# A change to a kernel

A Trainium2 kernel in raw Bass for eight cores. Each change is traced through the code before it is run; then its result is given, and at the end why.

## The inputs

From the reference program:

~~~python
kernel_name = 'mk_seq_postln_d1_jaxref_r8_28b925'
_drawn_inputs = setup_inputs
def setup_inputs(seed: int=0):
    np.random.seed(seed)
    _w = jnp.asarray
    def _L0_attn_setup():
        import math
        import jax, jax.numpy as jnp
        import numpy as np
        B, T, C, H = (8, 128, 128, 16)
        HD = C // H
        key = jax.random.key(seed)
        ks = jax.random.split(key, 7)
        return {'x': jax.random.normal(ks[0], (B, T, C), dtype=jnp.float32), 'Wattn': jax.random.normal(ks[1], (C, 3 * C), dtype=jnp.float32) * 0.02, 'battn': jax.random.normal(ks[2], (3 * C,), dtype=jnp.float32) * 0.02, 'Wproj': jax.random.normal(ks[3], (C, C), dtype=jnp.float32) * 0.02, 'bproj': jax.random.normal(ks[4], (C,), dtype=jnp.float32) * 0.02, 'embk': jax.random.normal(ks[5], (T, HD), dtype=jnp.float32) * 0.02, 'embv': jax.random.normal(ks[6], (T, HD), dtype=jnp.float32) * 0.02}
    _L0_attn_in = _L0_attn_setup()
    def _L0_ffn_setup():
        import jax, jax.numpy as jnp
        import numpy as np
        B, S, H, I, E_ROUTED, TOP_K = (8, 256, 128, 256, 8, 2)
        def _expert(x, Wg, Wu, Wd):
            return jax.nn.silu(x @ Wg.T) * (x @ Wu.T) @ Wd.T
        key = jax.random.key(seed)
        ks = jax.random.split(key, 9)
        s = 0.02
        return {'x': jax.random.normal(ks[0], (B, S, H), dtype=jnp.float32), 'Wg_s': jax.random.normal(ks[1], (I, H), dtype=jnp.float32) * s, 'Wu_s': jax.random.normal(ks[2], (I, H), dtype=jnp.float32) * s, 'Wd_s': jax.random.normal(ks[3], (H, I), dtype=jnp.float32) * s, 'Wg': jax.random.normal(ks[4], (E_ROUTED, I, H), dtype=jnp.float32) * s, 'Wu': jax.random.normal(ks[5], (E_ROUTED, I, H), dtype=jnp.float32) * s, 'Wd': jax.random.normal(ks[6], (E_ROUTED, H, I), dtype=jnp.float32) * s, 'Wr': jax.random.normal(ks[7], (E_ROUTED, H), dtype=jnp.float32) * s, 'rb': jnp.zeros((E_ROUTED,), dtype=jnp.float32)}
    _L0_ffn_in = _L0_ffn_setup()
    _d = {'L0_attn_x': _L0_attn_in['x'], 'L0_attn_Wattn': _L0_attn_in['Wattn'], 'L0_attn_battn': _L0_attn_in['battn'], 'L0_attn_Wproj': _L0_attn_in['Wproj'], 'L0_attn_bproj': _L0_attn_in['bproj'], 'L0_attn_embk': _L0_attn_in['embk'], 'L0_attn_embv': _L0_attn_in['embv'], 'L0_ffn_Wg_s': _L0_ffn_in['Wg_s'], 'L0_ffn_Wu_s': _L0_ffn_in['Wu_s'], 'L0_ffn_Wd_s': _L0_ffn_in['Wd_s'], 'L0_ffn_Wg': _L0_ffn_in['Wg'], 'L0_ffn_Wu': _L0_ffn_in['Wu'], 'L0_ffn_Wd': _L0_ffn_in['Wd'], 'L0_ffn_Wr': _L0_ffn_in['Wr'], 'L0_ffn_rb': _L0_ffn_in['rb']}
    _x0 = _d['L0_attn_x']
    _d['L0_attn_x'] = jax.random.normal(jax.random.fold_in(jax.random.key(seed), 1), (16, 256, 128), dtype=_x0.dtype)
    del _x0
    return _d
def setup_inputs(seed=0):
    import zlib
    import numpy as np
    out = dict(_drawn_inputs(seed))
    spreads = {'L0_ffn_rb': (0.0, 0.8)}
    factors = {'L0_attn_Wattn': 7.242,
     'L0_attn_battn': 8.0,
     'L0_attn_Wproj': 6.179,
     'L0_attn_bproj': 2.747,
     'L0_attn_embk': 8.0,
     'L0_attn_embv': 8.0,
     'L0_ffn_Wg_s': 6.703,
     'L0_ffn_Wu_s': 6.509,
     'L0_ffn_Wd_s': 6.449,
     'L0_ffn_Wg': 8.0,
     'L0_ffn_Wu': 8.0,
     'L0_ffn_Wd': 8.0,
     'L0_ffn_Wr': 8.0}
    for name, (base, spread) in spreads.items():
        noise = np.random.default_rng([zlib.crc32(name.encode()), seed]).standard_normal(out[name].shape)
        drawn = base * np.exp(spread * noise) if base else spread * noise
        out[name] = jnp.asarray(drawn.astype(out[name].dtype))
    for name, factor in factors.items():
        out[name] = (out[name] * factor).astype(out[name].dtype)
    return out
~~~

## The kernel

This version passes the check below. Parts that the changes do not touch are left out, as marked.

~~~python
from contextlib import ExitStack
import concourse.bass as bass
from concourse import mybir
ALU = mybir.AluOpType
ACT = mybir.ActivationFunctionType
AX = mybir.AxisListType
F32 = mybir.dt.float32
F16 = mybir.dt.float16
BF16 = mybir.dt.bfloat16
I32 = mybir.dt.int32
CORES = 8
P = 128
EPS = 1e-5
H = 16
# ... lines 15 to 22 left out
        self.half, self.root, self.prod, self.square = (work[:, i, :] for i in range(4))
# ... lines 24 to 28 left out
def layer_norm_step(nc, dve, chain, base, src, src_ready, w, step):
# ... lines 30 to 48 left out
    elif step == 6:
        nc.vector.scalar_tensor_tensor(out=w.square, in0=w.square, scalar=-5.0 / 3.0, in1=w.square, op0=ALU.add,
                                       op1=ALU.mult).then_inc(chain, 1)
    elif step == 7:
        for to in (w.root, w.prod):
            nc.vector.scalar_tensor_tensor(out=to, in0=w.square, scalar=1.25, in1=to, op0=ALU.add,
                                           op1=ALU.mult).then_inc(chain, 1)
    elif step == 8:
        nc.vector.tensor_tensor(w.square, w.prod, w.root, ALU.mult).then_inc(chain, 1)
        nc.vector.tensor_scalar(w.half, w.root, -1.5 ** 3, None, ALU.mult).then_inc(chain, 1)
    elif step == 9:
        nc.vector.scalar_tensor_tensor(out=w.root, in0=w.square, scalar=-2.0 / 3.0, in1=w.half, op0=ALU.add,
                                       op1=ALU.mult).then_inc(chain, 1)
def layer_norm_apply(nc, dve, root_ready, value, dst, src, w, done):
    dve.wait_ge(root_ready, value)
    for i in range(w.rows):
        nc.vector.tensor_scalar(dst[:, i, :], src[:, i, :], w.mean_var[:, i, 0:1], w.root[:, i:i + 1], ALU.subtract,
                                ALU.mult).then_inc(done, 1)
def attention_and_experts(nc, x, first, Wkv, xT1, bv, Wp, bp, ekrows, evrows, Wup, Wdn, WrT, rb,
                          ident_in, masks_in, quad_mask_in, seld_in, causal_in, tri_in, out):
    B, T, C = x.shape
    D = C // H
    REL = T - P
    G = T // 8
    PAIRS = G // 2
    SCALE = 1.0 / float(D) ** 0.5
    QUADS = H // 4
    E1, I = Wup.shape[2], Wup.shape[3]
    E = E1 - 1
    TILES = B * T // P
    CH = T // P
# ... lines 80 to 86 stand in the diff
    assert B == 2 and C == P and T == 2 * P and D == 8 and I == 2 * P
    ctx = ExitStack()
    with ctx:
        def sem(name):
            return ctx.enter_context(nc.semaphore(name))
        def sb(name, shape, dt):
            return ctx.enter_context(nc.sbuf_tensor(name, shape, dt))
        xTh = sb("xTh", [P, TILES * P], F16)
        xTl = sb("xTl", [P, TILES * P], F16)
        wuph = sb("wuph", [P, 2, E1, I], F16)
        wupl = sb("wupl", [P, 2, E1, I], F16)
        wdnh = sb("wdnh", [P, E1, 2, C], F16)
        wdnl = sb("wdnl", [P, E1, 2, C], F16)
# ... lines 100 to 102 left out
        tri = sb("tri", [P, E, E], F32)
        ident = sb("ident", [P, P], F32)
        wp = sb("wp", [P, C], F32)
        yT1 = [sb(f"yT1_{n}", [P, T], F32) for n in range(B)]
        sums = [sb(f"sums{n}", [P, G], F32) for n in range(B)]
        sums_turned = [sb(f"sums_turned{n}", [G, P], F32) for n in range(B)]
        rden = [sb(f"rden{n}", [P, T], F32) for n in range(B)]
        yT2 = [sb(f"yT2_{n}", [P, T], F32) for n in range(B)]
        xpb = [sb(f"xpb{n}", [P, 2, C], F32) for n in range(B)]
        ln = [LayerNorm(sb, f"ln{n}", CH) for n in range(B)]
        ln2 = [LayerNorm(sb, f"ln2_{c}", CH) for c in range(B)]
        eps_col = sb("eps_col", [P, 1], F32)
        std = sb("std", [P, CH], F32)
        root_warm = sb("root_warm", [P, 1], F32)
        silu_warm = sb("silu_warm", [P, 1], F32)
# ... lines 118 to 125 stand in the diff
        wr32 = sb("wr32", [P, E], F32)
        first_in = sb("first_in", [P, T + C + 2], F32)
        wkv = sb("wkv", [P, 2 * C], F32)
# ... lines 129 to 142 left out
        evw = sb("evw", [P, 2, 16, 8, D], F32)
# ... lines 144 to 147 left out
        quads = sb("quads", [P, QUADS * (G * 32 + 2 * T)], F16)
        q_quad = quads[:, 0:QUADS * G * 32].rearrange("p (q g c) -> p q g c", q=QUADS, g=G)
        q_spread, k_spread = (quads[:, at:at + QUADS * T].rearrange("p (q t) -> p q t", q=QUADS)
                              for at in (QUADS * G * 32, QUADS * (G * 32 + T)))
        q2rep = [sb("q2rep0", [P, H, T // 2], F16), sb("q2rep1", [P, H, T], F16)]
        q2 = [sb(f"q2_{m}", [P, G, P], F16) for m in range(B)]
        ks = [sb(f"ks{m}", [P, 2, T], F16) for m in range(B)]
        v1 = [sb(f"v1_{m}", [P, 2, H, 32], F32) for m in range(B)]
        nmax = sb("nmax", [P, G], F32)
# ... lines 157 to 166 stand in the diff
        by_unit = qbd[:, :, :, :].rearrange("p a g c -> p (a g c)").bitcast(F32)
        acc = [by_unit[:, TOK * c:TOK * (c + 1)].rearrange("p (i c) -> p i c", i=CH) for c in range(0, 2)]
        res = [by_unit[:, TOK * c:TOK * (c + 1)].rearrange("p (i c) -> p i c", i=CH) for c in range(2, 4)]
        sg = [by_unit[:, TOK * i:TOK * (i + 1)] for i in range(4, 4 + HELD)]
        hid = [by_unit[:, TOK * i:TOK * (i + 1)] for i in range(4 + HELD, 4 + 2 * HELD)]
        hidh, hidl = ([quads[:, TOK * i:TOK * (i + 1)] for i in range(at, at + KEPT)] for at in (0, KEPT))
        SEL = TB + [XB]
        GU, DB = TB + S[0:2], S[2:4]
        rows = XB[:, 0:2 * C].rearrange("p (i c) -> p i c", i=2)
        LG = XB[:, T:T + TILES * E]
        qd = [nc.dram_tensor(f"qd{m}", [2, D, H, (T // 2, T)[m]], F16, kind="Internal").ap() for m in range(B)]
# ... lines 178 to 192 stand in the diff
        bv_in = sem("bv_in")
        bp_in = sem("bp_in")
        masks_ready = sem("masks_ready")
        quad_mask_ready = sem("quad_mask_ready")
        seld_ready = sem("seld_ready")
        causal_ready = sem("causal_ready")
        ident_ready = sem("ident_ready")
# ... lines 200 to 208 stand in the diff
        v_rest_ready = sem("v_rest_ready")
        nmax_ready = sem("nmax_ready")
# ... lines 211 to 216 stand in the diff
        k_ready = sem("k_ready")
        qhi_done = sem("qhi_done")
        qlo_done = sem("qlo_done")
# ... lines 220 to 239 left out
        tr_out_a = sem("tr_out_by_scalar")
        tr_out_v = sem("tr_out_by_vector")
        y_ready = sem("y_ready")
# ... lines 243 to 249 stand in the diff
        y1_back = [sem("y1_back0"), sem("y1_back1")]
        y2_back = [sem("y2_back0"), sem("y2_back1")]
        ln_chain = sem("ln_chain")
# ... lines 253 to 255 left out
        ysum_done = sem("ysum_done")
        yT_done = sem("yT_done")
        xpb_done = sem("xpb_done")
        proj_ready = sem("proj_ready")
        xturn_ready = sem("xturn_ready")
        xh_done = sem("xh_done")
# ... lines 262 to 267 stand in the diff
        up_ready = sem("up_ready")
        silu_done = sem("silu_done")
# ... lines 270 to 285 left out
        GROUPS = [(28, 1), (28, 0), (24, 1), (24, 0), (20, 1), (20, 0), (0, 0), (16, 1), (16, 0), (4, 0), (12, 0),
                  (8, 0)]
        SLOT = [[4, 5, 6, 7, 8, 9, 10, 11, 12, 13, None, None], [3, 4, 5, 6, 8, 9, 10, 11, 12, 13, None, None]]
        NG = len(GROUPS)
        PT1_LAST = 7
        BY_DVE = [[2, 4, 7, 9], [1, 3, 4, 5, 7, 9, 10]]
        BY_ACT = [[i for i in range(NG) if i not in by_dve] for by_dve in BY_DVE]
# ... lines 293 to 300 left out
        def y_bank(i, n):
            if i < 2:
                return bank(i, n)
            return bank(2 + i % 2, n) if n else TB[i % 2]
# ... lines 305 to 311 left out
        def group_out_wait(eng, n, g):
            done, by = (tr_out_a, BY_ACT) if g in BY_ACT[n] else (tr_out_v, BY_DVE)
            eng.wait_ge(done, sum(map(len, by[:n])) + count(g, by[n]))
# ... lines 315 to 334 left out
        def _(sp):
# ... lines 336 to 340 left out
            def spread_q(m):
                sp.wait_ge(q_spill[m], 32)
                src = qd[m].rearrange("a d h t -> (a d) (h t)")
                sp.dma_start(q2rep[m][:, :, :].rearrange("p h t -> p (h t)"),
                             src.unsqueeze(1).broadcast_to([2 * D, 8, src.shape[1]])).then_inc(q2rep_in[m], 16)
            def spill_quads(i, part_done, src, spilled):
                sp.wait_ge(*part_done)
                sp.dma_start(qk_by_channel[i].rearrange("a c t -> c a t"), src[:, :, :]).then_inc(spilled, 16)
# ... lines 349 to 357 left out
            def back_y1(n):
                sp.wait_ge(y1_spill[n], 16)
                sp.dma_start(yT1[n][:, :], by_channel(n)).then_inc(y1_back[n], 16)
# ... lines 361 to 364 left out
            def spread_rden(n):
                sp.wait_ge(rden_spill[n], 16)
                sp.dma_start(rden[n][:, :], rdend[n].unsqueeze(0).broadcast_to([D, H, T])).then_inc(y1_back[n], 16)
            def spill_y2(n):
                y_out_wait(sp, n, 2)
                y_out_wait(sp, n, 3)
                for quad in range(4):
                    at = slice(32 * quad, 32 * quad + 32)
# ... lines 373 to 382 stand in the diff
            sp.dma_start(masks[:, :, :].rearrange("p a s -> p (a s)"), masks_in).then_inc(masks_ready, 16)
            sp.dma_start(wkv[:, :], Wkv).then_inc(wkv_in, 16)
# ... lines 385 to 399 left out
            sp.dma_start(evw[:, :, :, :, :].rearrange("p b j r d -> p (b j r d)"), evrows).then_inc(ev_in, 16)
# ... lines 401 to 406 left out
            sp.dma_start(tri[:, :, :].rearrange("p a b -> p (a b)"), tri_in).then_inc(router_in, 16)
# ... lines 408 to 420 left out
            for c in range(B):
                sp.wait_ge(fin_done, (c + 1) * CH)
                sp.dma_start(o[:, c * CH:c * CH + CH, :], res[c][:, :, :]).then_inc(stored, 16)
            sp.wait_ge(stored, 16 * B)
        @block.gpsimd
        def _(pool):
            for base, width in ((0, P), (PB[G // 2], 2 * P)):
                by_group = prob[:, base:base + G // 2 * width].rearrange("p (g w) -> p g w", w=width)
                for part in range(2):
                    g = part * G // 4
                    nc.gpsimd.memset(by_group[:, g:g + G // 4, width - P + 8 * g + 16:width], 0.0).then_inc(prob_zeroed, 1)
            def residual(n):
# ... lines 433 to 478 stand in the diff
                                        ALU.subtract).then_inc(lo_done, 1)
            for n in range(B * UNITS):
                low(n)
        @block.tensor
        def _(pe):
            def keep_warm(times):
                for _ in range(times):
# ... lines 486 to 492 left out
            def project_v(m, bank_):
                for i in range(2):
                    last = nc.tensor.matmul(bank_[:, C * i:C * i + C], xTb[m][:, P * i:P * i + P], wv, start=True,
                                            stop=True)
                last.then_inc(v_ready, 1)
            def select(s):
# ... lines 499 to 502 left out
                for a in range(2):
                    pe.wait_ge((qbdh_v, qbdl_v)[a], min(s, 2) + 1)
                    last = nc.tensor.matmul(SEL[s][64 * a:64 * a + 64, :], seld[:, :],
# ... lines 506 to 522 left out
            def scores(n, o):
# ... lines 524 to 546 left out
                else:
                    for a in range(2):
                        for quad in range(QUADS):
                            at = slice(32 * quad, 32 * quad + 32)
                            nc.tensor.matmul(bank(o, n)[at, 256 * a:256 * a + W2], q_quad[:, quad, 2 * j + a, :],
                                             k_spread[:, quad, 0:W2], start=(a == 0), stop=False,
                                             skip_group_check=True, tile_position=(0, 32 * quad))
# ... lines 554 to 556 left out
                for a in range(2):
# ... lines 558 to 561 left out
                    nc.tensor.matmul(out_[:, s0:W2], qr, ekh[:, off + s0:off + W2], start=False, stop=False,
                                     skip_group_check=True)
                    nc.tensor.matmul(out_[:, s0:W2], qr, ekl[:, off + s0:off + W2], start=False, stop=False,
                                     skip_group_check=True)
                nc.tensor.matmul(bank(o, n)[:, :].rearrange("p (a w) -> p a w", a=2)[:, :, W2 - 16:W2],
                                 causal_sel[:, 0:P], causal_sel[:, P:P + 32].rearrange("p (a s) -> p a s", a=2),
                                 start=False, stop=True, skip_group_check=True).then_inc(score_ready, 1)
            def turn(n, i):
                g0, blk = GROUPS[i]
                done = 1 + max(ORDER.index(g0 // 2), ORDER.index(g0 // 2 + 1))
                pe.wait_ge(exp_done, n * PAIRS + done)
                if i >= 3:
                    group_out_wait(pe, n, i - 3)
# ... lines 575 to 578 left out
                for j in range(4):
                    at = PB[g0 + j] + P * blk
                    last = nc.tensor.transpose(TB[i % 3][:, P * j:P * j + P], prob[:, at:at + P], ident[:, :])
                last.then_inc(tr_ready, 1)
            def content(n, i, blk):
                if blk == 1:
                    group_out_wait(pe, n, PT1_LAST)
                    pe.wait_ge(exp_done, n * PAIRS + 13 + i)
                else:
                    group_out_wait(pe, n, BY_ACT[n][-1])
                    group_out_wait(pe, n, BY_DVE[n][-1])
                src = (pt1 if blk else pt0)[:, :].rearrange("p (g h t) -> p g h t", h=H, t=8)
                for jj in range(2):
                    for hq in range(4):
                        h = 4 * (2 * i + jj) + hq
                        o = bank(i, n)[32 * hq:32 * hq + 32, T * jj + P * blk:T * jj + T]
                        last = nc.tensor.matmul(o, v1[n][:, blk, h, :], src[:, :, h, :],
                                                start=(jj == 0 and blk == 1), stop=(blk == 0),
# ... lines 597 to 622 stand in the diff
            def project_out(n):
                if n == 0:
                    pe.wait_ge(v_done, 2)
# ... lines 626 to 629 left out
                pe.wait_ge(yT_done, n + 1)
                for i in range(2):
                    last = nc.tensor.matmul(XB[:, C * i:C * i + C], yT1[n][:, P * i:P * i + P], wp[:, :], start=(i == 0),
                                            stop=True, skip_group_check=True)
                last.then_inc(proj_ready, 1)
            def turn_rows(n):
                pe.wait_ge(x1_done, 2 * n + 2)
                for i in range(2):
                    last = nc.tensor.transpose(XB[:, P * i:P * i + P], acc[n][:, i, :], ident[:, :])
                last.then_inc(xturn_ready, 1)
# ... lines 640 to 680 left out
            turn(0, NG - 1)
# ... lines 682 to 684 left out
            content(0, 0, 0)
            content(0, 1, 0)
            turn_sums(0)
# ... lines 688 to 695 stand in the diff
                        turn(1, i)
            content(1, 0, 1)
            turn(1, NG - 2)
# ... lines 699 to 712 stand in the diff
                if u == 0:
                    pe.wait_ge(xl_done, c + 1)
                if n >= HELD:
                    pe.wait_ge(hid_done, n - HELD + 1)
                elif n == 2:
                    pe.wait_ge(sums_out, 2)
                elif n >= len(TB):
# ... lines 720 to 728 left out
            def down(n):
# ... lines 730 to 732 left out
                elif n >= 2:
                    pe.wait_ge(acc_done, (n - 1 if n < B * E1 - 1 else n - 3) * CH)
# ... lines 735 to 738 left out
                for half in range(2):
                    pe.wait_ge(hi_done, 2 * n + half + 1)
                    pe.wait_ge(lo_done, 2 * n + half + 1)
                    for i in range(CH):
                        hh, hl = (t[(2 * n + half) % KEPT][:, P * i:P * i + P] for t in (hidh, hidl))
                        o = down_bank(n)[:, P * i:P * i + P]
                        nc.tensor.matmul(o, hh, wdnh[:, e, half, :], start=(half == 0 and i == 0), stop=False,
                                         skip_group_check=True)
                        nc.tensor.matmul(o, hh, wdnl[:, e, half, :], start=False, stop=False, skip_group_check=True)
                        end = nc.tensor.matmul(o, hl, wdnh[:, e, half, :], start=False, stop=(half == 1),
                                               skip_group_check=True)
# ... lines 750 to 767 left out
        def _(act):
            def bias_q(m):
# ... lines 770 to 772 left out
                nc.scalar.activation(qs[m][:, 0, :], XB[:, 0:T], ACT.Identity, bias=bqk_col[:, 0:1]).then_inc(qhi_done, 1)
            def bias_k(m, kb):
                act.wait_ge(k_ready, m + 1)
                nc.scalar.activation(ks[m][:, 0, :], kb, ACT.Identity, bias=bks_col[:, 0:1]).then_inc(khi_done, 1)
            def exps(n, o):
                j = ORDER[o]
                act.wait_ge(max_done, n * PAIRS + o + 1)
                if n and o in (0, 12):
                    act.wait_ge(tr_ready, n * NG - (2 if o == 0 else 0))
                W2 = 16 * (j + 1)
                for a in range(2):
                    g = 2 * j + a
                    last = nc.scalar.activation(prob[:, PB[g]:PB[g] + W2], bank(o, n)[:, 256 * a:256 * a + W2],
                                                ACT.Exp, bias=nmax[:, g:g + 1], accum_out=sums[n][:, g:g + 1])
                last.then_inc(exp_done, 1)
            def turned(n, i):
                g0, blk = GROUPS[i]
                act.wait_ge(tr_ready, n * NG + i + 1)
                dst = pt1[:, P * (g0 - G // 2):P * (g0 - G // 2) + 512] if blk else pt0[:, P * g0:P * g0 + 512]
                nc.scalar.activation(dst, TB[i % 3][:, :], ACT.Copy).then_inc(tr_out_a, 1)
            def take_y(n, i):
                y_ready_wait(act, n, i)
                if i == 0:
                    if n:
                        act.wait_ge(y1_spill[n - 1], 16)
                    nc.scalar.activation(z1[:, 0:2, :], bank(0, n)[:, :], ACT.Copy).then_inc(y_out_a, 1)
                else:
# ... lines 800 to 808 stand in the diff
                nc.scalar.activation(sums_turned[n][:, :], TB[2][0:G, 0:P], ACT.Copy).then_inc(sums_out, 1)
            def rows_hi(n):
                act.wait_ge(xturn_ready, n + 1)
                nc.scalar.activation(xTh[:, n * T:n * T + T], XB[:, 0:T], ACT.Copy).then_inc(xh_done, 1)
# ... lines 813 to 819 stand in the diff
            bias_q(0)
            act.wait_ge(bks_ready, 1)
# ... lines 822 to 825 left out
            for n in range(B):
# ... lines 827 to 870 left out
        def _(dve):
# ... lines 872 to 893 left out
            def quads(first_quad):
                dve.wait_ge(q_spread_in, 4 * 16)
                dve.wait_ge(quad_mask_ready, 16)
                for quad in range(first_quad, first_quad + 2):
                    nc.vector.tensor_tensor(*by_quad_head(quad), ALU.mult).then_inc(quad_v, 1)
            def q_by_token(m, p):
                dve.wait_ge(q2rep_in[m], 16)
                nc.vector.tensor_tensor(*by_token(m, p), ALU.mult).then_inc(q2_done, 1)
            def take_selected(s):
                g = G - 4 * (s + 1)
                dve.wait_ge(sel_ready, s + 1)
                nc.vector.tensor_tensor(q2[0][:, g:g + 4, :], SEL[s][:, :].rearrange("p (g c) -> p g c", g=4),
                                        masks[:, 1, :].unsqueeze(1).broadcast_to([P, 4, P]), ALU.mult).then_inc(sel_done, 1)
            def maxima(n, o):
# ... lines 908 to 910 left out
                nc.vector.tensor_reduce(nmax[:, 2 * j:2 * j + 2],
                                        bank(o, n)[:, :].rearrange("p (a w) -> p a w", a=2)[:, :, 0:W2],
                                        AX.X, ALU.max, negate=True).then_inc(max_done, 1)
            def turned(n, i):
                g0, blk = GROUPS[i]
                dve.wait_ge(tr_ready, n * NG + i + 1)
                dst = pt1[:, P * (g0 - G // 2):P * (g0 - G // 2) + 512] if blk else pt0[:, P * g0:P * g0 + 512]
                nc.vector.tensor_copy(dst, TB[i % 3][:, :]).then_inc(tr_out_v, 1)
            def take_y(n, i):
                y_ready_wait(dve, n, i)
                if i == 1:
                    if n:
                        dve.wait_ge(y1_spill[n - 1], 16)
                    nc.vector.tensor_copy(z1[:, 2:4, :], bank(1, n)[:, :].rearrange("p (j t) -> p j t", j=2)).then_inc(y_out_v, 1)
                else:
# ... lines 926 to 943 stand in the diff
                    dve.wait_ge(xpb_done, n + 1)
                    nc.vector.tensor_tensor(xpb[n][:, :, :], rows, xpb[n][:, :, :], ALU.add).then_inc(residual_done, 1)
                elif step <= LayerNorm.STEPS:
                    layer_norm_step(nc, dve, ln_chain, n * ln[0].count(), xpb[n], lambda i: (residual_done, n + 1), ln[n],
                                    step - 1)
# ... lines 949 to 954 left out
            def add_bias(c):
                dve.wait_ge(logit_ready, c + 1)
                nc.vector.tensor_tensor(logit[:, c * CH:c * CH + CH, :],
                                        LG[:, E * CH * c:E * CH * (c + 1)].rearrange("p (t e) -> p t e", e=E),
                                        rb_bc[:, :].unsqueeze(1).broadcast_to([P, CH, E]), ALU.add).then_inc(logit_done, 1)
            nc.vector.memset(warm[:, :], 0.0).then_inc(warm_ready, 1)
            for c in range(B):
                nc.vector.memset(weight[c][:, :, 0:1], 1.0).then_inc(ones_done, 1)
            nc.vector.memset(eps_col[:, :], EPS).then_inc(eps_ready, 1)
            nc.vector.memset(nmax[:, :], 0.0).then_inc(nmax_ready, 1)
            for m in range(B):
                nc.vector.memset(v1[m][:, :, :, D:32], 0.0).then_inc(v_rest_ready, 1)
            nc.vector.memset(ekl[64:P, :], 0.0).then_inc(ek_ready, 1)
            dve.wait_ge(xT_in[0], 16)
            nc.vector.tensor_scalar(bks_col[:, :], bqk_col[:, 1:2], SCALE, None, ALU.mult).then_inc(bks_ready, 1)
            dve.wait_ge(wkv_in, 16)
            nc.vector.tensor_scalar(wk, wk, SCALE, None, ALU.mult).then_inc(wk_scaled, 1)
# ... lines 972 to 1030 left out
            def hidden(n):
# ... lines 1032 to 1034 left out
                nc.vector.tensor_tensor(hid[n % HELD][:, :], sg[n % HELD][:, :], GU[n % HELD][:, TOK:2 * TOK],
                                        ALU.mult).then_inc(hid_done, 1)
            def add(n):
                c, e = n // E1, n % E1
                dve.wait_ge(down_ready, n + 1)
                if e == 0:
                    dve.wait_ge(rank_chain, (c + 1) * RANK)
                    dve.wait_ge(ones_done, 2)
                    dve.wait_ge(x1_done, 2 * c + 2)
                for i in range(CH):
                    if e:
                        dve.wait_ge(acc_done, (n - 1) * CH + i + 1)
                    nc.vector.scalar_tensor_tensor(out=acc[c][:, i, :], in0=down_bank(n)[:, P * i:P * i + P],
                                                   scalar=weight[c][:, i, e:e + 1], in1=acc[c][:, i, :],
                                                   op0=ALU.mult, op1=ALU.add).then_inc(acc_done, 1)
            def rank_step(c, step):
                mine = gate[:, c * CH:c * CH + CH, :].unsqueeze(3).broadcast_to([P, CH, E, E])
# ... lines 1052 to 1082 stand in the diff
                                    lambda i: (acc_done, (c + 1) * SUMS - CH + i + 1), ln2[c], step)
                else:
                    layer_norm_apply(nc, dve, ln2_chain, (c + 1) * ln2[0].count(), res[c], acc[c], ln2[c], fin_done)
            def between(n, slot):
                c, e = n // E1, n % E1
                at = 3 * e + slot
                if at == 1:
                    add_bias(c)
                if 4 <= at < 4 + RANK:
# ... lines 1092 to 1130 left out
def kernel(L0_attn_x, L0_attn_Wattn, L0_attn_battn, L0_attn_Wproj, L0_attn_bproj, L0_attn_embk,
# ... lines 1132 to 1138 left out
    B, T, C = x.shape
    mine = B // CORES
    E = L0_ffn_Wr.shape[0]
    bqkv = f(L0_attn_battn)
    last = L0_attn_embk.shape[0] - 1
# ... lines 1144 to 1162 left out
    tri = np.broadcast_to(np.tril(np.ones((E, E), np.float32), -1).reshape(1, -1), (128, E * E))
# ... lines 1164 to 1182 left out
~~~

## The check

Each version is built for the chip and then run in the instruction-level simulator with its race detector on. The run must end, and the outputs must be finite and agree with the reference within bounds. A version can fail by a data race, a semaphore race, a deadlock, NaN or inf, wrong values, a read of memory that it has not written, or a refusal by the build. The simulator fills memory that was never written with NaN and refuses most reads of bytes that still belong to an earlier tile. The race detector takes semaphore waits and drains, with what follows from them, as order. Queue order serves between TensorE's matmuls and transposes, except in the row-tile case below; on another engine it does not order a compute instruction's write after an earlier compute instruction's read, whatever the distance. It also counts as data races, when nothing orders them, two engines on one PSUM bank and 32-partition quadrant, reads included; two matmuls from different row tiles of one tiling mode into one bank and quadrant; and two Pool instructions in which different Q7 cores both read or both write the same 16 partitions, the cores being counted from each operand's start partition. A wait on an engine's compute instruction covers its earlier compute instructions. Most reads of SBUF or PSUM bytes last written under another tensor's name are refused, padding included.

## Change 1, to the kernel above

~~~diff
--- before.py
+++ after.py
@@ -80,7 +80,7 @@
     TOK = T
     UNITS = 2 * E1
     SUMS = E1 * CH
-    RANK = 8
+    RANK = 5
     LAG, KEPT = 4, 10
     HELD = 5
     FLUSH = 1
@@ -118,8 +118,8 @@
         logit = sb("logit", [P, TILES, E], F32)
         half_turn = sb("half_turn", [P, TILES, E], F32)
         gate = sb("gate", [P, TILES, E], F32)
-        gt = sb("gt", [P, CH, E, E], F32)
-        eq = sb("eq", [P, CH, E, E], F32)
+        ahead = sb("ahead", [P, CH, E, 2, E], F32)
+        gt, eq = (ahead[:, :, :, i, :] for i in range(2))
         rank = sb("rank", [P, CH, E], F32)
         weight = [sb(f"weight{c}", [P, CH, E1], F32) for c in range(B)]
         w32 = sb("w32", [P, 2, E1 * I], F32)
@@ -157,10 +157,10 @@
         WB = [P * (g // (G // 2) + 1) for g in range(G)]
         PB = [sum(WB[:g]) for g in range(G)]
         prob = sb("prob", [P, sum(WB)], F32)
-        pt0 = sb("pt0", [P, G * P], F32)
-        pt1 = sb("pt1", [P, G * P // 2], F32)
+        pt = sb("pt", [P, (G + G // 2) * P], F32)
+        pt0, pt1 = pt[:, 0:G * P], pt[:, G * P:(G + G // 2) * P]
         z1 = sb("z1", [P, H // 4, T], F32)
-        z2 = sb("z2", [P, H, 4, 16], F32)
+        z2 = sb("z2", [P, H, 2 * 4, 8], F32)
         S = [ctx.enter_context(nc.psum_tensor(f"S{i}", [P, 512], F32)) for i in range(4)]
         TB = [ctx.enter_context(nc.psum_tensor(f"TB{i}", [P, 512], F32)) for i in range(3)]
         XB = ctx.enter_context(nc.psum_tensor("XB", [P, 512], F32))
@@ -178,15 +178,19 @@
         qk_by_channel = [nc.dram_tensor(f"{name}_by_channel", [2, P, T], F16, kind="Internal").ap() for name in "qk"]
         y1d = [nc.dram_tensor(f"y1d{n}", [H // 4, P, T], F32, kind="Internal").ap() for n in range(B)]
         rdend = [nc.dram_tensor(f"rdend{n}", [H, T], F32, kind="Internal").ap() for n in range(B)]
-        Z2_ROW = H * 4 * 16
-        Y2_BLOCK = 32 * Z2_ROW + 4 * 16
+        Z2_ROW = H * 2 * 4 * 8
+        Y2_BLOCK = 32 * Z2_ROW + 4 * 8
         y2d = [nc.dram_tensor(f"y2d{n}", [4, Y2_BLOCK], F32, kind="Internal").ap() for n in range(B)]
         def by_channel(n):
             src = y1d[n][0, 0, 0:1]
             return bass.AP(tensor=src.tensor, offset=src.offset, ap=[[T, D], [32 * T, H], [1, T]])
-        def own_windows(n, half):
-            src = y2d[n][2 * half, 0:1]
-            return bass.AP(tensor=src.tensor, offset=src.offset, ap=[[4 * 16, D * H], [D * Z2_ROW + 16, 8], [1, 16]])
+        def own_windows(n, a, half):
+            src = y2d[n][2 * a, 4 * 8 * half:4 * 8 * half + 1]
+            return bass.AP(tensor=src.tensor, offset=src.offset, ap=[[2 * 4 * 8, D * H], [D * Z2_ROW + 8, 8], [1, 8]])
+        def by_window(y):
+            return y[:, :].rearrange("p (w a j) -> p a w j", a=2, j=8)
+        def turned_windows(y):
+            return y[:, :].rearrange("p (a w j) -> p a w j", a=2, j=8)
         xT_in = [sem("first_in"), sem("xT1_in")]
         xb_in = [sem("xb_in0"), sem("xb_in1")]
         wkv_in = sem("wkv_in")
@@ -200,9 +204,7 @@
         ek_in = sem("ek_in")
         ev_in = sem("ev_in")
         wp_in = sem("wp_in")
-        w32_in = sem("w32_in")
-        wup_hi_in = [sem("wup_hi_in0"), sem("wup_hi_in1")]
-        wdn_hi_in = sem("wdn_hi_in")
+        w32_in = [sem(f"w32_in{i}") for i in range(3)]
         router_in = sem("router_in")
         warm_ready = sem("warm_ready")
         prob_zeroed = sem("prob_zeroed")
@@ -211,6 +213,7 @@
         bks_ready = sem("bks_ready")
         wk_scaled = sem("wk_scaled")
         ek_ready = sem("ek_ready")
+        w_hi_done = sem("w_hi_done")
         w_lo_done = sem("w_lo_done")
         wr_done = sem("wr_done")
         q_ready = sem("q_ready")
@@ -243,7 +246,7 @@
         y_out_a = sem("y_out_by_scalar")
         y_out_v = sem("y_out_by_vector")
         y1_spill = [sem("y1_spill0"), sem("y1_spill1")]
-        y2_spill = [[sem(f"y2_spill{n}_{half}") for half in range(2)] for n in range(B)]
+        y2_spill = [[sem(f"y2_spill{n}_{a}") for a in range(2)] for n in range(B)]
         sums_ready = sem("sums_ready")
         sums_out = sem("sums_out")
         rden_spill = [sem("rden_spill0"), sem("rden_spill1")]
@@ -262,6 +265,7 @@
         xl_done = sem("xl_done")
         logit_ready = sem("logit_ready")
         logit_done = sem("logit_done")
+        half_turned = sem("half_turned")
         gate_done = sem("gate_done")
         rank_chain = sem("rank_chain")
         ones_done = sem("ones_done")
@@ -373,10 +377,12 @@
                     sp.dma_start(y2d[n][quad, 0:32 * Z2_ROW].rearrange("(p f) -> p f", p=32),
                                  z2[at, :, :, :].rearrange("p h w j -> p (h w j)")).then_inc(y2_spill[n][quad // 2], 16)
             def back_y2(n):
-                for half in range(2):
-                    sp.wait_ge(y2_spill[n][half], 32)
-                    sp.dma_start(yT2[n][:, P * half:P * half + P].rearrange("p (w j) -> p w j", j=16),
-                                 own_windows(n, half)).then_inc(y2_back[n], 16)
+                for a in range(2):
+                    sp.wait_ge(y2_spill[n][a], 32)
+                    for half in range(2):
+                        at = P * a + T // 4 * half
+                        sp.dma_start(yT2[n][:, at:at + T // 4].rearrange("p (w j) -> p w j", j=8),
+                                     own_windows(n, a, half)).then_inc(y2_back[n], 16)
             def load_xb(n):
                 sp.dma_start(xb[n][:, :, :], x[n].rearrange("(i p) c -> p i c", p=P)).then_inc(xb_in[n], 16)
             sp.dma_start(first_in[:, :], first).then_inc(xT_in[0], 16)
@@ -433,46 +439,37 @@
                 pool.wait_ge(xb_in[n], 16)
                 nc.gpsimd.tensor_tensor(xpb[n][:, :, :], xb[n][:, :, :],
                                         bp_bc[:, :].unsqueeze(1).broadcast_to([P, 2, C]), ALU.add).then_inc(xpb_done, 1)
-            def low_half(i, hi, lo):
-                pool.wait_ge(w32_in, 16 * (i + 1))
+            def split_weights(i, hi, lo):
+                pool.wait_ge(w32_in[i], 16)
+                nc.gpsimd.tensor_copy(hi, w32[:, i % 2, :]).then_inc(w_hi_done, 1)
+                pool.wait_ge(w_hi_done, i + 1)
                 nc.gpsimd.tensor_tensor(lo, w32[:, i % 2, :], hi, ALU.subtract).then_inc(w_lo_done, 1)
             def load_weights(i, src):
                 if i >= 2:
                     pool.wait_ge(w_lo_done, i - 1)
-                pool.dma_start(w32[:, i % 2, :], src).then_inc(w32_in, 16)
-            def load_up():
-                load_weights(0, Wup[:, 0, :, :].rearrange("p e i -> p (e i)"))
-                for w in range(2):
-                    pool.dma_start(wuph[:, w, :, :].rearrange("p e i -> p (e i)"),
-                                   Wup[:, w, :, :].rearrange("p e i -> p (e i)")).then_inc(wup_hi_in[w], 16)
-                    if w == 0:
-                        load_weights(1, Wup[:, 1, :, :].rearrange("p e i -> p (e i)"))
+                pool.dma_start(w32[:, i % 2, :], src).then_inc(w32_in[i], 16)
             pool.wait_ge(k_spread_in, 4 * 16)
             pool.wait_ge(q2rep_in[1], 16)
             pool.wait_ge(ev_in, 16)
-            load_up()
+            for w in range(2):
+                load_weights(w, Wup[:, w, :, :].rearrange("p e i -> p (e i)"))
             pool.wait_ge(bp_in, 16)
             residual(0)
             pool.wait_ge(q2_done, 2 + len(PIECES))
-            pool.wait_ge(wup_hi_in[0], 16)
-            low_half(0, wuph[:, 0, :, :].rearrange("p e i -> p (e i)"),
-                     wupl[:, 0, :, :].rearrange("p e i -> p (e i)"))
+            split_weights(0, wuph[:, 0, :, :].rearrange("p e i -> p (e i)"),
+                          wupl[:, 0, :, :].rearrange("p e i -> p (e i)"))
             pool.wait_ge(router_in, 3 * 16)
             nc.gpsimd.tensor_copy(wrh[:, :], wr32[:, :]).then_inc(wr_done, 1)
             residual(1)
             pool.wait_ge(wr_done, 1)
             nc.gpsimd.tensor_tensor(wrl[:, :], wr32[:, :], wrh[:, :], ALU.subtract).then_inc(wr_done, 1)
-            pool.wait_ge(wup_hi_in[1], 16)
-            low_half(1, wuph[:, 1, :, :].rearrange("p e i -> p (e i)"),
-                     wupl[:, 1, :, :].rearrange("p e i -> p (e i)"))
-            pool.wait_ge(y2_back[0], 32)
-            pool.dma_start(wdnh[:, :, :, :].rearrange("p e a c -> p (e a c)"),
-                           Wdn.rearrange("p e a c -> p (e a c)")).then_inc(wdn_hi_in, 16)
+            split_weights(1, wuph[:, 1, :, :].rearrange("p e i -> p (e i)"),
+                          wupl[:, 1, :, :].rearrange("p e i -> p (e i)"))
+            pool.wait_ge(y2_back[0], 4 * 16)
             load_weights(2, Wdn.rearrange("p e a c -> p (e a c)"))
-            pool.wait_ge(wdn_hi_in, 16)
             pool.wait_ge(x1_done, 2)
-            low_half(2, wdnh[:, :, :, :].rearrange("p e a c -> p (e a c)"),
-                     wdnl[:, :, :, :].rearrange("p e a c -> p (e a c)"))
+            split_weights(2, wdnh[:, :, :, :].rearrange("p e a c -> p (e a c)"),
+                          wdnl[:, :, :, :].rearrange("p e a c -> p (e a c)"))
             def low(n):
                 pool.wait_ge(hi_done, n + 1)
                 nc.gpsimd.tensor_tensor(hidl[n % KEPT][:, :], hid[n % HELD][:, :], hidh[n % KEPT][:, :],
@@ -597,26 +594,25 @@
                                                 skip_group_check=True, tile_position=(0, 32 * hq))
                 if blk == 0:
                     last.then_inc(y_ready, 1)
-            def relative(n, i, blk):
-                p0 = pt0[:, :].rearrange("p (b tt a h t) -> p b tt a h t", b=2, a=2, h=H, t=8)
-                p1 = pt1[:, :].rearrange("p (tt a h t) -> p tt a h t", a=2, h=H, t=8)
-                if blk and n:
+            def relative(n, i):
+                p0 = pt[:, 0:G * P].rearrange("p (b w a h t) -> p b w a h t", b=2, a=2, h=H, t=8)
+                early = pt[:, :].rearrange("p (b w a h t) -> p b w a h t", b=3, a=2, h=H, t=8)
+                group_out_wait(pe, n, BY_ACT[n][-1])
+                group_out_wait(pe, n, BY_DVE[n][-1])
+                if n:
                     pe.wait_ge(exp_done, n * PAIRS + 13 + i)
-                elif blk:
-                    group_out_wait(pe, n, NG - 3 + i % 2)
-                for jj in range(8):
-                    j = 8 * (i - 2) + jj
-                    for half in range(blk, 2):
-                        for u in range(2):
-                            w = slice(4 * u, 4 * u + 4)
-                            at = 64 * half + 32 * u
-                            lhs = evw[:, 1 - (half - blk), 15 - j, w, :].rearrange("p r d -> p (r d)")
-                            src = p1[:, w, j // 8, :, j % 8] if blk else p0[:, half, w, j // 8, :, j % 8]
-                            last = nc.tensor.matmul(y_bank(i, n)[at:at + 32, 4 * H * jj:4 * H * (jj + 1)], lhs, src,
-                                                    start=(jj == 0 and half == blk), stop=(blk == 0),
-                                                    skip_group_check=True, tile_position=(0, at))
-                if blk == 0:
-                    last.then_inc(y_ready, 1)
+                for jj in range(4):
+                    j = 4 * (i - 2) + jj
+                    tiles = [(a, u, slice(4 * u, 4 * u + 4), 64 * a + 32 * u) for a in range(2) for u in range(2)]
+                    for a, u, w, at in tiles:
+                        lhs = evw[:, 1, 15 - 8 * a - j, w, :].rearrange("p r d -> p (r d)")
+                        nc.tensor.matmul(y_bank(i, n)[at:at + 32, P * jj:P * jj + P], lhs, early[:, 0:3:2, w, a, :, j],
+                                         start=(jj == 0), stop=False, skip_group_check=True, tile_position=(0, at))
+                    for a, u, w, at in tiles:
+                        lhs = evw[:, 0, 15 - 8 * a - j, w, :].rearrange("p r d -> p (r d)")
+                        last = nc.tensor.matmul(y_bank(i, n)[at:at + 32, P * jj + 4 * H:P * jj + P], lhs, p0[:, 1, w, a, :, j],
+                                                start=False, stop=True, skip_group_check=True, tile_position=(0, at))
+                last.then_inc(y_ready, 1)
             def turn_sums(n):
                 pe.wait_ge(rden_done, n + 1)
                 nc.tensor.transpose(TB[2][0:G, 0:P], sums[n][:, :], ident[:, :]).then_inc(sums_ready, 1)
@@ -688,8 +684,7 @@
             pe.wait_ge(ev_in, 16)
             for o in range(2, PAIRS):
                 if o < len(Y_ORDER):
-                    relative(0, o, 1)
-                    relative(0, o, 0)
+                    relative(0, o)
                 scores(1, o)
                 for i in range(NG):
                     if SLOT[1][i] == o:
@@ -699,14 +694,12 @@
             content(1, 1, 1)
             turn(1, NG - 1)
             project_out(0)
-            relative(1, 2, 1)
-            relative(1, 3, 1)
             content(1, 0, 0)
             content(1, 1, 0)
             turn_sums(1)
-            relative(1, 2, 0)
+            relative(1, 2)
             turn_rows(0)
-            relative(1, 3, 0)
+            relative(1, 3)
             def up(c, u):
                 e, half = u // 2, u % 2
                 n = c * UNITS + u
@@ -800,9 +793,9 @@
                     if n:
                         for half in range(2):
                             act.wait_ge(y2_spill[n - 1][half], 32)
-                    j0 = 8 * (i - 2)
-                    nc.scalar.activation(z2[:, :, :, j0:j0 + 8].rearrange("p h t j -> p j t h"),
-                                         y_bank(i, n)[:, :].rearrange("p (j t h) -> p j t h", j=8, t=4),
+                    j0 = 4 * (i - 2)
+                    nc.scalar.activation(z2[:, :, :, j0:j0 + 4].rearrange("p h w j -> p j w h"),
+                                         y_bank(i, n)[:, :].rearrange("p (j w h) -> p j w h", j=4, w=8),
                                          ACT.Copy).then_inc(y_out_a, 1)
             def take_sums(n):
                 act.wait_ge(sums_ready, n + 1)
@@ -813,7 +806,10 @@
             def gates(c):
                 act.wait_ge(logit_done, c + 1)
                 nc.scalar.activation(half_turn[:, c * CH:c * CH + CH, :], logit[:, c * CH:c * CH + CH, :], ACT.Tanh,
-                                     scale=0.5).then_inc(gate_done, 1)
+                                     scale=0.5).then_inc(half_turned, 1)
+                act.wait_ge(half_turned, c + 1)
+                nc.scalar.activation(gate[:, c * CH:c * CH + CH, :], half_turn[:, c * CH:c * CH + CH, :], ACT.Copy,
+                                     scale=0.5, bias=0.5).then_inc(gate_done, 1)
             act.wait_ge(nmax_ready, 1)
             nc.scalar.activation(nmax[:, 0:1], nmax[:, 0:1], ACT.Exp)
             act.wait_ge(xT_in[0], 16)
@@ -926,18 +922,20 @@
                     if n:
                         for half in range(2):
                             dve.wait_ge(y2_spill[n - 1][half], 32)
-                    j0 = 8 * (i - 2)
-                    nc.vector.tensor_copy(z2[:, :, :, j0:j0 + 8].rearrange("p h t j -> p j t h"),
-                                          y_bank(i, n)[:, :].rearrange("p (j t h) -> p j t h", j=8, t=4)).then_inc(y_out_v, 1)
+                    j0 = 4 * (i - 2)
+                    nc.vector.tensor_copy(z2[:, :, :, j0:j0 + 4].rearrange("p h w j -> p j w h"),
+                                          y_bank(i, n)[:, :].rearrange("p (j w h) -> p j w h", j=4, w=8)).then_inc(y_out_v, 1)
             def invert(n):
                 dve.wait_ge(exp_done, (n + 1) * PAIRS)
                 nc.vector.reciprocal(sums[n][:, :], sums[n][:, :]).then_inc(rden_done, 1)
             def normalise(n):
                 dve.wait_ge(y1_back[n], 32)
-                dve.wait_ge(y2_back[n], 32)
-                nc.vector.tensor_tensor(yT2[n][:, :], yT1[n][:, :], yT2[n][:, :], ALU.add).then_inc(ysum_done, 1)
+                dve.wait_ge(y2_back[n], 4 * 16)
+                nc.vector.tensor_tensor(turned_windows(yT2[n]), by_window(yT1[n]), turned_windows(yT2[n]),
+                                        ALU.add).then_inc(ysum_done, 1)
                 dve.wait_ge(ysum_done, n + 1)
-                nc.vector.tensor_tensor(yT1[n][:, :], yT2[n][:, :], rden[n][:, :], ALU.mult).then_inc(yT_done, 1)
+                nc.vector.tensor_tensor(by_window(yT1[n]), turned_windows(yT2[n]), by_window(rden[n]),
+                                        ALU.mult).then_inc(yT_done, 1)
             def first_norm_step(n, step):
                 if step == 0:
                     dve.wait_ge(proj_ready, n + 1)
@@ -1052,31 +1050,22 @@
                 other = gate[:, c * CH:c * CH + CH, :].unsqueeze(2).broadcast_to([P, CH, E, E])
                 if step == 0:
                     dve.wait_ge(gate_done, c + 1)
-                    nc.vector.tensor_scalar(gate[:, c * CH:c * CH + CH, :], half_turn[:, c * CH:c * CH + CH, :], 0.5, 0.5,
-                                            ALU.mult, ALU.add).then_inc(rank_chain, 1)
+                    nc.vector.tensor_tensor(gt, other, mine, ALU.is_gt).then_inc(rank_chain, 1)
                 elif step == 1:
-                    dve.wait_ge(rank_chain, c * RANK + 1)
-                    nc.vector.tensor_tensor(gt[:, :, :, :], other, mine, ALU.is_gt).then_inc(rank_chain, 1)
+                    nc.vector.tensor_tensor(eq, other, mine, ALU.is_equal).then_inc(rank_chain, 1)
                 elif step == 2:
-                    nc.vector.tensor_tensor(eq[:, :, :, :], other, mine, ALU.is_equal).then_inc(rank_chain, 1)
+                    dve.wait_ge(rank_chain, c * RANK + 2)
+                    nc.vector.tensor_tensor(eq, eq, tri[:, :, :].unsqueeze(1).broadcast_to([P, CH, E, E]),
+                                            ALU.mult).then_inc(rank_chain, 1)
                 elif step == 3:
                     dve.wait_ge(rank_chain, c * RANK + 3)
-                    nc.vector.tensor_tensor(eq[:, :, :, :], eq[:, :, :, :],
-                                            tri[:, :, :].unsqueeze(1).broadcast_to([P, CH, E, E]),
-                                            ALU.mult).then_inc(rank_chain, 1)
+                    nc.vector.tensor_reduce(rank[:, :, :], ahead[:, :, :, :, :].rearrange("p t e k f -> p t e (k f)"), AX.X,
+                                            ALU.add).then_inc(rank_chain, 1)
                 elif step == 4:
                     dve.wait_ge(rank_chain, c * RANK + 4)
-                    nc.vector.tensor_tensor(gt[:, :, :, :], gt[:, :, :, :], eq[:, :, :, :], ALU.add).then_inc(rank_chain, 1)
-                elif step == 5:
-                    dve.wait_ge(rank_chain, c * RANK + 5)
-                    nc.vector.tensor_reduce(rank[:, :, :], gt[:, :, :, :], AX.X, ALU.add).then_inc(rank_chain, 1)
-                elif step == 6:
-                    dve.wait_ge(rank_chain, c * RANK + 6)
-                    nc.vector.tensor_scalar(rank[:, :, :], rank[:, :, :], 1.5, None, ALU.is_lt).then_inc(rank_chain, 1)
-                elif step == 7:
-                    dve.wait_ge(rank_chain, c * RANK + 7)
-                    nc.vector.tensor_tensor(weight[c][:, :, 1:E1], rank[:, :, :], gate[:, c * CH:c * CH + CH, :],
-                                            ALU.mult).then_inc(rank_chain, 1)
+                    nc.vector.scalar_tensor_tensor(out=weight[c][:, :, 1:E1], in0=rank[:, :, :], scalar=1.5,
+                                                   in1=gate[:, c * CH:c * CH + CH, :], op0=ALU.is_lt,
+                                                   op1=ALU.mult).then_inc(rank_chain, 1)
             def finish_step(c, step):
                 if step < LayerNorm.STEPS:
                     layer_norm_step(nc, dve, ln2_chain, c * ln2[0].count(), acc[c],
~~~

### Trace

**Step 1, the diff in order.**
- `RANK` goes from 8 to 5.
- `gt` and `eq` become slices of `ahead` [P, 2, 8, 2, 8].
- `pt0` and `pt1` become slices of `pt`; `z2` becomes [P, 16, 8, 8].
- `Z2_ROW`, `Y2_BLOCK` and `own_windows` change; `by_window` and `turned_windows` are new.
- `w32_in` becomes three semaphores, the hi-load semaphores go, and `w_hi_done` and `half_turned` are new.
- `back_y2` issues four DMAs per n; the waits on `y2_back` become 64.
- Pool casts the hi weights itself.
- `relative` is one pass with 128-column matmuls, and its calls move.
- `take_y`, `gates`, `normalise` and `rank_step` follow.

**Step 2, `pt` views.** G = 32, so `pt` has 48·128 = 6144 columns. `early` with b=3, a=2, h=16, t=8 gives w = 8 and strides b 2048, w 256, a 128, h 8, t 1. b=0 is queries 0-127 on key block 0, b=1 is queries 128-255 on key block 0, and b=2 is `pt1`. `0:3:2` picks b = 0 and 2. With `w` and h that is 2·4·16 = 128 columns, three free dims. All twelve groups fill 4096+2048 columns, and both `group_out_wait` lines cover the last group of each engine (for n=0, 11 and 9; for n=1, 11 and 10). No byte is read unwritten.

**Step 3, is the arithmetic of `relative` the same?** The old evw index was `1 - (half - blk)`: 1 for (half 0, blk 0) and (half 1, blk 1), 0 for (half 1, blk 0). New: index 1 with b = 0 and 2, index 0 with `p0[:, 1, ...]`, into columns 64-127 of each 128. The old `15 - j` with j = 8a + t is now `15 - 8 * a - j`, range 0..15. First trip i=2, jj=0 gives t=0; the last, i=3, jj=3, gives t=7. It matches.

**Step 4, accumulation flags.** Each of the four positions 64a+32u is its own quadrant. `start=(jj == 0)` fires once per quadrant, on its first matmul. At jj=0 the second matmul adds on columns 64-127, whose bits are set. At jj=1 the first matmul finds columns 128-255 clear and overwrites, as the Trainium skill's page "PSUM — Partial Sum Buffer" describes for a matmul without `first_mm`. Columns 0-63 of each 128 never get stop=True. Does that matter? The skill states that `last_mm` has no observable effect, and the calls carry `skip_group_check=True`. Four slots of 128 fill 512 columns, one bank.

**Step 5, banks and write-after-read.** For n=0 the banks are TB[0] and TB[1]. Their last turns, 9 and 10, are evacuated before the waits pass. For n=1 the `exp_done` wait n·PAIRS+13+i is kept. The removed early calls took only their own waits; content(1,·,0) carries its own. Can `turned(1, 0)` overwrite `pt1` under relative(0, 3)? turn(1, 0) sits in slot 3, after relative(0, 3) on the PE, and `turned` waits `tr_ready`, so the earlier matmuls are complete. turn's guards on TB against y are in left-out lines 575-578; the order of those calls is unchanged.

**Step 6, `z2` to DRAM and back.** Bank columns are (j 4, w 8, h 16), as `take_y` reads them. A row is h·64 + w·8 + j, with Z2_ROW = 1024. `own_windows` steps 64 over c = 16d + h, hence d·1024 + h·64. The window step 8200 is eight rows plus one window. At window 4 it is 32800 = Y2_BLOCK, the next quad. The last element in a quad is 24600+32+8128+7 = 32767, inside the 32768 written. Quads 2a and 2a+1 are exactly what `y2_spill[n][a]` ≥ 32 covers. Overwriting `z2` for n=1 waits for both spills.

**Step 7, `normalise`.** `yT2` is laid out as at = 128a + 64·half, then (w 8, j 8). `turned_windows` reads (a, w16, j) with w16 = 8·half + w. `by_window` gives token 16·w16 + 8a + j, which equals 128·half + 16w + 8a + t. The output `yT1` is in natural order. The `ysum_done` wait orders its rewrite. Four DMAs make 64, which both printed waits ask for.

**Step 8, weights on Pool.** The copy is behind `w32_in[i]`; the subtraction waits `w_hi_done` ≥ i+1, so each Pool read-after-write has a wait. load_weights(2) reuses slot 0 after `w_lo_done` ≥ 1, and lo(0) came after copy(0). 9·256 = 2304 = 9·2·128 columns. Does the PE see hi finished? `w_lo_done` implies it, since lo is issued after the hi wait; the PE wait line itself is left out. All operands start at partition 0, so cores keep their own partitions.

**Step 9, gates.** `half_turned` ≥ c+1 orders the Copy after Tanh. 0.5·x is exact, so scale and bias give the old bits. The bias is an immediate, which the skill's "ScalarE: Activation LUTs" allows; it also puts copy in every table set. `gate_done` follows the second instruction.

**Step 10, ranks.** c=0: gt makes 1, eq 2; the mask waits 2 and makes 3; the reduce waits 3 and makes 4; the last waits 4 and makes 5. For c=1, step 0 writes `gt` without a chain wait: is the c=0 reduce finished reading? DVE already waited `rank_chain` ≥ 4 in step 4, and the fourth increment is the reduce. `rank` is rewritten after the wait for 8, past the 5 of its reader. `(k f)` merges 16 contiguous elements; gt + eq·tri is the same count, and (rank < 1.5)·gate the same weight. `gt` has strides 128, 16, 1, within three free dims.

**Step 11, scheduling of the shorter chain.** Rank steps now run at at = 4..8, ending earlier, so `add`'s wait for (c+1)·5 is met sooner. Whether later work in `between` begins at 4+RANK is in left-out lines from 1092 and stays open.

**Step 12, weighing.** SBUF totals do not grow, and semaphores grow by one. No fault stands in the printed lines. The riskiest new access is step 0's unwaited write of `gt` for c=1, closed by `dve.wait_ge(rank_chain, c * RANK + 4)` of c=0; the next is the strided read in `own_windows`, closed by the count in step 6. The forecast is a pass, with some doubt left on the unseen use of `RANK`.

Verdict before the run: it passes the check (chance of passing: 85 in 100).

### Result

The version passed the check. It also gave the right result on a Trainium2 chip.

## Why change 1 passed

A near version failed with a semaphore race:

~~~text
SemaphoreRace: Pool (I-150) waits for semaphore $115 w32_in >= 16, which can be met by Pool (I-144) (incremented it to 16) and also by Pool (I-145) (incremented it to 32): on hardware the wait may pass after either.
~~~

From that version to this one:

~~~diff
--- before.py
+++ after.py
@@ -205,5 +205,5 @@
         ev_in = sem("ev_in")
         wp_in = sem("wp_in")
-        w32_in = sem("w32_in")
+        w32_in = [sem(f"w32_in{i}") for i in range(3)]
         router_in = sem("router_in")
         warm_ready = sem("warm_ready")
@@ -441,5 +441,5 @@
                                         bp_bc[:, :].unsqueeze(1).broadcast_to([P, 2, C]), ALU.add).then_inc(xpb_done, 1)
             def split_weights(i, hi, lo):
-                pool.wait_ge(w32_in, 16 * (i + 1))
+                pool.wait_ge(w32_in[i], 16)
                 nc.gpsimd.tensor_copy(hi, w32[:, i % 2, :]).then_inc(w_hi_done, 1)
                 pool.wait_ge(w_hi_done, i + 1)
@@ -448,5 +448,5 @@
                 if i >= 2:
                     pool.wait_ge(w_lo_done, i - 1)
-                pool.dma_start(w32[:, i % 2, :], src).then_inc(w32_in, 16)
+                pool.dma_start(w32[:, i % 2, :], src).then_inc(w32_in[i], 16)
             pool.wait_ge(k_spread_in, 4 * 16)
             pool.wait_ge(q2rep_in[1], 16)
~~~

The place that could most easily break is the pair of weight loads in flight together. The loop `for w in range(2)` issues `load_weights(0)` and `load_weights(1)` with no wait between, and `split_weights(0)` then reads `w32[:, 0, :]`. What keeps it right is `w32_in[i]` on both sides: each load has its own semaphore, and `pool.wait_ge(w32_in[i], 16)` can be met only by load i.

The near version put both loads on one `w32_in`. Its wait `16 * (i + 1)` is 16 for i = 0, and the message says I-144 or I-145 can meet it; these are likely loads 0 and 1. The message gives the rule. The Trainium skill's page "DMA: Bandwidth & Descriptors" agrees: two DMAs in flight on one semaphore can fill the count before the first has landed.

The passing kernel before change 1 had the same shared wait. There `pool.wait_ge(wup_hi_in[0], 16)` stood before it, on a DMA issued between the two loads. Likely the detector took that as covering load 0 (not run). The same page says that completion is not FIFO per issuing engine in general, and names one semaphore per in-flight slot as the safe form. Change 1 removed that DMA and its wait, so the shared wait for 16 needed another cure, here the split semaphore.

The trace in hindsight. The forecast was right. Step 8 touches the deciding line with "The copy is behind `w32_in[i]`", but never says that both loads are in flight or why three semaphores are used; step 12 ranks `gt` and `own_windows` as riskier. Recounted: 12 · 512 = 6144 columns in `pt`; 24600 + 32 + 8128 + 7 = 32767; four semaphores removed and five added. Step 5 (lines 575-578), step 8 (the PE wait on the weights) and step 11 (lines from 1092) rested on left-out lines. The pass closes those doubts for the check, and the chip gave the right result in its run.

To carry over. When a change removes a DMA and its wait from between two loads that share a semaphore, check whether the lower wait can be met by the later load, and whether each load in flight has its own semaphore.
